# A change to a kernel

A Trainium2 kernel in Tile for eight cores. Each change is traced through the code before it is run; then its result is given, and at the end why.

## The inputs

From the reference program:

~~~python
kernel_name = 'mk_prb_d1_jaxref_r2_24aaca'
_drawn_inputs = setup_float32
def setup_float32(seed: int=0):
    np.random.seed(seed)
    _w = jnp.asarray
    def _L0_attn_setup():
        import jax, jax.numpy as jnp
        import numpy as np
        EMB = 512
        HEADS = 16
        HEAD_DIM = EMB // HEADS
        key = jax.random.key(0)
        ks = jax.random.split(key, 5)
        B, N = (2, 1024)
        x = jax.random.normal(ks[0], (B, N, EMB), dtype=jnp.float32)
        lim_qkv = 1.0 / np.sqrt(EMB)
        qkv_w = jax.random.uniform(ks[1], (3 * EMB, EMB), minval=-lim_qkv, maxval=lim_qkv, dtype=jnp.float32)
        qkv_b = jax.random.uniform(ks[2], (3 * EMB,), minval=-lim_qkv, maxval=lim_qkv, dtype=jnp.float32)
        proj_w = jax.random.uniform(ks[3], (EMB, EMB), minval=-lim_qkv, maxval=lim_qkv, dtype=jnp.float32)
        proj_b = jax.random.uniform(ks[4], (EMB,), minval=-lim_qkv, maxval=lim_qkv, dtype=jnp.float32)
        return {'x': x, 'qkv_w': qkv_w, 'qkv_b': qkv_b, 'proj_w': proj_w, 'proj_b': proj_b}
    _L0_attn_in = _L0_attn_setup()
    def _L0_ffn_setup():
        import jax, jax.numpy as jnp
        import numpy as np
        TOP_K = 2
        key = jax.random.key(0)
        ks = jax.random.split(key, 6)
        B, S, D, E = (8, 2048, 512, 8)
        s = 1.0 / np.sqrt(D)
        return {'x': jax.random.normal(ks[0], (B, S, D), dtype=jnp.float32), 'Wr': jax.random.normal(ks[1], (D, E), dtype=jnp.float32) * s, 'br': jnp.zeros((E,), dtype=jnp.float32), 'W1': jax.random.normal(ks[2], (E, D, D), dtype=jnp.float32) * s, 'b1': jnp.zeros((E, D), dtype=jnp.float32), 'W2': jax.random.normal(ks[3], (E, D, D), dtype=jnp.float32) * s, 'b2': jnp.zeros((E, D), dtype=jnp.float32)}
    _L0_ffn_in = _L0_ffn_setup()
    _d = {'L0_attn_x': _L0_attn_in['x'], 'L0_attn_qkv_w': _L0_attn_in['qkv_w'], 'L0_attn_qkv_b': _L0_attn_in['qkv_b'], 'L0_attn_proj_w': _L0_attn_in['proj_w'], 'L0_attn_proj_b': _L0_attn_in['proj_b'], 'L0_ffn_Wr': _L0_ffn_in['Wr'], 'L0_ffn_br': _L0_ffn_in['br'], 'L0_ffn_W1': _L0_ffn_in['W1'], 'L0_ffn_b1': _L0_ffn_in['b1'], 'L0_ffn_W2': _L0_ffn_in['W2'], 'L0_ffn_b2': _L0_ffn_in['b2']}
    _x0 = _d['L0_attn_x']
    _d['L0_attn_x'] = jax.random.normal(jax.random.fold_in(jax.random.key(0), 1), (4, 2048, 512), dtype=_x0.dtype)
    del _x0
    return _d
def setup_float32(seed=0):
    import zlib
    import numpy as np
    out = dict(_drawn_inputs(seed))
    spreads = {'L0_ffn_br': (0.0, 0.1), 'L0_ffn_b1': (0.0, 0.1), 'L0_ffn_b2': (0.0, 0.1)}
    factors = {'L0_attn_qkv_w': 3.531, 'L0_attn_qkv_b': 4.175, 'L0_attn_proj_b': 3.037}
    for name, (base, spread) in spreads.items():
        noise = np.random.default_rng([zlib.crc32(name.encode()), seed]).standard_normal(out[name].shape)
        drawn = base * np.exp(spread * noise) if base else spread * noise
        out[name] = jnp.asarray(drawn.astype(out[name].dtype))
    for name, factor in factors.items():
        out[name] = (out[name] * factor).astype(out[name].dtype)
    return out
def setup_inputs():
    return {k: jnp.asarray(v).astype(jnp.bfloat16) for k, v in setup_float32(0).items()}
~~~

## The kernel

This version passes the check below.

~~~python
import concourse.bass as bass
import concourse.tile as tile
from contextlib import ExitStack
from concourse import masks, mybir
F32 = mybir.dt.float32
BF16 = mybir.dt.bfloat16
I32 = mybir.dt.int32
U32 = mybir.dt.uint32
AF = mybir.ActivationFunctionType
ALU = mybir.AluOpType
AX = mybir.AxisListType
ACT = mybir.EngineType.Activation
PE = mybir.EngineType.PE
DVE = mybir.EngineType.DVE
PSUM = bass.MemoryType.PSUM
D = 512
OWN = 1024
QC = 256
EPS = 1e-5
SCALE = 32 ** -0.5
GAMMA = 70.0
def input_shard_spec():
    return {"L0_attn_x": (("core_a", "core_b"), None, None)}
def kernel(tc: tile.TileContext, ins: dict, outs: list) -> None:
    nc = tc.nc
    ins = {k: v[tuple(slice(None) for _ in v.shape)] for k, v in ins.items()}
    x = ins["L0_attn_x"]
    qkv_w, qkv_b = ins["L0_attn_qkv_w"], ins["L0_attn_qkv_b"]
    proj_w, proj_b = ins["L0_attn_proj_w"], ins["L0_attn_proj_b"]
    Wr, br = ins["L0_ffn_Wr"], ins["L0_ffn_br"]
    W1, b1 = ins["L0_ffn_W1"], ins["L0_ffn_b1"]
    W2, b2 = ins["L0_ffn_W2"], ins["L0_ffn_b2"]
    out = outs[0][:, :, :].flatten_outer_dims()
    pid = nc.sync.partition_id()
    half = pid % 2
    base_own = nc.sync.snap(half * OWN)
    base_oth = nc.sync.snap(OWN - half * OWN)
    with ExitStack() as st:
        st.enter_context(tc.manual_schedule(engines={PE, ACT, DVE}))
        const = st.enter_context(tc.tile_pool(name="const", bufs=1))
        work = st.enter_context(tc.tile_pool(name="work", bufs=2))
        lnp = st.enter_context(tc.tile_pool(name="lnp", bufs=3))
        pp = st.enter_context(tc.tile_pool(name="pp", bufs=4))
        pap = st.enter_context(tc.tile_pool(name="pap", bufs=4))
        shp = st.enter_context(tc.tile_pool(name="shp", bufs=1))
        qp = st.enter_context(tc.tile_pool(name="qp", bufs=6))
        xt = [const.tile([128, 2, D], BF16, name=f"x{i}") for i in range(4)]
        xt += [shp.tile([128, 2, D], BF16, name=f"x{i}", offset=16 * 1024 + (i - 4) * 2048) for i in range(4, 8)]
        def load_x(eng, i, bases):
            src = x[0, bass.ds(bases[i // 4] + (i % 4) * 256, 256), :]
            eng.dma_start(out=xt[i][:], in_=src.rearrange("(t p) d -> p t d", p=128))
        qw_v = qkv_w.rearrange("(b p) d -> p b d", p=128)
        wraw = shp.tile([128, 12, D], BF16, name="wraw", offset=0)
        praw = shp.tile([128, 4, D], BF16, name="praw", offset=12 * 1024)
        bases = [base_own, base_oth]
        nc.scalar.dma_start(out=wraw[:, 4, :], in_=qw_v[:, 4, :])
        for i in range(8):
            load_x(nc.sync, i, bases)
        epst = const.tile([128, 1], F32, name="epst")
        nc.gpsimd.memset(epst[:], EPS)
        warm = const.tile([128, 1], F32, name="warm")
        nc.scalar.activation(warm[:], epst[:], AF.Sqrt)
        ident = const.tile([128, 128], BF16, name="ident")
        masks.make_identity(nc, ident[:])
        qb = const.tile([128, 12], BF16, name="qb")
        nc.scalar.dma_start(out=qb[:], in_=qkv_b.rearrange("(b p) -> p b", p=128))
        nc.scalar.dma_start(out=wraw[:, 0, :], in_=qw_v[:, 0, :])
        for b in (8, 9):
            nc.scalar.dma_start(out=wraw[:, b, :], in_=qw_v[:, b, :])
        bvb = const.tile([128, D], BF16, name="bvb")
        nc.scalar.dma_start(out=bvb[:], in_=qkv_b[1024:1536].unsqueeze(0).broadcast_to([128, D]))
        x0r = const.tile([1, D], BF16, name="x0r")
        nc.sync.dma_start(out=x0r[:], in_=x[0, 0:1, :])
        x0c = const.tile([128, 4], BF16, name="x0c")
        nc.sync.dma_start(out=x0c[:], in_=x[0, 0, :].rearrange("(k p) -> p k", p=128))
        wr = const.tile([128, 4, 8], BF16, name="wr")
        nc.sync.dma_start(out=wr[:], in_=Wr.rearrange("(k p) e -> p k e", p=128))
        brr = const.tile([1, 8], BF16, name="brr")
        nc.sync.dma_start(out=brr[:], in_=br.unsqueeze(0))
        for g in range(1, 4):
            for part in range(3):
                if part < 2 or g > 1:
                    nc.sync.dma_start(out=wraw[:, part * 4 + g, :], in_=qw_v[:, part * 4 + g, :])
        nc.sync.dma_start(out=praw[:], in_=proj_w.rearrange("(b p) d -> p b d", p=128))
        onesb = const.tile([128, 128], BF16, name="onesb")
        nc.gpsimd.memset(onesb[:], 1.0)
        halves = const.tile([128, 32], BF16, name="halves")
        nc.gpsimd.memset(halves[:], 0.5)
        selr = const.tile([128, 128], BF16, name="selr")
        nc.gpsimd.memset(selr[:], 0.0)
        blk = const.tile([128, 128], BF16, name="blk")
        nc.gpsimd.memset(blk[:], 0.0)
        for j in range(4):
            nc.gpsimd.memset(selr[32 * j:32 * j + 1, :], 1.0)
            nc.gpsimd.memset(blk[32 * j:32 * j + 32, 32 * j:32 * j + 32], 1.0)
        sel3 = const.tile([3, 128], BF16, name="sel3")
        nc.gpsimd.memset(sel3[:], 1.0)
        nc.gpsimd.memset(sel3[0:1, :], 2.0)
        qbf = const.tile([128, 8], F32, name="qbf")
        xnT = [const.tile([128, 4, 256], BF16, name=f"xnT{i}") for i in range(8)]
        xn, mvs, sds = {}, {}, {}
        def ln_stats(i):
            st6 = lnp.tile([128, 2, 6], F32, name="st6")
            mvs[i] = lnp.tile([128, 2, 2], F32, name="mv")
            sds[i] = lnp.tile([128, 2], F32, name="sd")
            for t in range(2):
                nc.vector.bn_stats(st6[:, t, :], xt[i][:, t, :])
                nc.vector.bn_aggr(mvs[i][:, t, :], st6[:, t, :])
        def ln_sqrt(i):
            nc.scalar.activation(sds[i][:], mvs[i][:, :, 1], AF.Sqrt, bias=epst[:])
        def ln_apply(i):
            rs = lnp.tile([128, 2], F32, name="rs")
            nm = lnp.tile([128, 2], F32, name="nm")
            nc.vector.reciprocal(rs[:], sds[i][:])
            nc.vector.scalar_tensor_tensor(nm[:], mvs[i][:, :, 0], -1.0, rs[:], op0=ALU.mult, op1=ALU.mult)
            xn[i] = lnp.tile([128, 2, D], BF16, name="xn")
            nc.gpsimd.tensor_scalar(xn[i][:, 0, :], xt[i][:, 0, :], rs[:, 0:1], nm[:, 0:1], op0=ALU.mult, op1=ALU.add)
            nc.gpsimd.tensor_scalar(xn[i][:, 1, :], xt[i][:, 1, :], rs[:, 1:2], nm[:, 1:2], op0=ALU.mult, op1=ALU.add)
        def transpose_pair(ps, i):
            for t in range(2):
                for k in range(4):
                    nc.tensor.transpose(ps[:, k, t * 128:t * 128 + 128], xn[i][:, t, k * 128:k * 128 + 128], ident[:])
            yield
            nc.scalar.copy(xnT[i][:], ps)
        wT = const.tile([128, 12, 4, 128], BF16, name="wT")
        pT = const.tile([128, 4, D], BF16, name="pT")
        def w_transpose(ps, blks, cp):
            ps = ps.rearrange("p (j k c) -> p j k c", j=2, k=4)
            for j, b in enumerate(blks):
                for k in range(4):
                    nc.tensor.transpose(ps[:, j, k, :], wraw[:, b, k * 128:k * 128 + 128], ident[:])
            yield
            for j, b in enumerate(blks):
                cp(wT[:, b], ps[:, j])
        def p_transpose(ps, k0):
            ps = ps.rearrange("p (k c) -> p k c", k=2)
            for k in range(2):
                for b in range(4):
                    nc.tensor.transpose(ps[:, k, b * 128:b * 128 + 128], praw[:, b, (k0 + k) * 128:(k0 + k) * 128 + 128], ident[:])
            yield
            nc.vector.tensor_copy(pT[:, k0:k0 + 2, :], ps)
        QT, CR, sqq = {}, {}, {}
        KT = [[const.tile([128, 512], BF16, name=f"KT{g}_{i}") for i in range(4)] for g in range(4)]
        V = [[const.tile([128, 2, 256], BF16, name=f"V{g}_{i}") for i in range(8)] for g in range(2)]
        kmx = [const.tile([128, 8], F32, name=f"kmx{g}") for g in range(4)]
        k2 = [const.tile([128, 1], F32, name=f"k2_{g}") for g in range(4)]
        sqk = {}
        def q_proj(ps, c, g):
            for k in range(4):
                nc.tensor.matmul(ps, wT[:, g, k, :], xnT[c][:, k, :], start=k == 0, stop=k == 3)
            yield
            QT[c, g] = qp.tile([128, QC], BF16, name="QT")
            nc.vector.tensor_scalar(QT[c, g][:], ps, qbf[:, g:g + 1], None, op0=ALU.add)
            sqq[c, g] = work.tile([128, QC], BF16, name="sqq")
            nc.gpsimd.tensor_tensor(sqq[c, g][:], QT[c, g][:], QT[c, g][:], op=ALU.mult)
        def q_shift(ps, c, g):
            nc.tensor.matmul(ps, blk[:], sqq[c, g][:], start=True, stop=True)
            yield
            b = work.tile([128, QC], F32, name="qn")
            nc.vector.tensor_scalar(b[:], ps, k2[g][:], None, op0=ALU.mult)
            nc.vector.tensor_scalar(b[:].bitcast(I32), b[:].bitcast(I32), 1, None, op0=ALU.logical_shift_right)
            nc.vector.tensor_scalar(b[:].bitcast(I32), b[:].bitcast(I32), float(0x1FC00100), None, op0=ALU.add)
            CR[c, g] = qp.tile([128, QC], BF16, name="CR")
            nc.vector.tensor_scalar(CR[c, g][:], b[:], -1.01 / SCALE, GAMMA / SCALE, op0=ALU.mult, op1=ALU.add)
        def k_proj(ps, g, i, on_act=False):
            for k in range(4):
                nc.tensor.matmul(ps, wT[:, 4 + g, k, :], xnT[i][:, k, :], start=k == 0, stop=k == 3)
            yield
            dst = KT[g][i // 2][:, (i % 2) * 256:(i % 2) * 256 + 256]
            if on_act:
                nc.scalar.activation(dst, ps, AF.Identity, bias=qbf[:, 4 + g:5 + g])
            else:
                nc.vector.tensor_scalar(dst, ps, qbf[:, 4 + g:5 + g], None, op0=ALU.add)
            if not on_act:
                k_sq(g, i)
        def k_sq(g, i):
            dst = KT[g][i // 2][:, (i % 2) * 256:(i % 2) * 256 + 256]
            sqk[g, i] = work.tile([128, 256], BF16, name="sqk", bufs=4)
            nc.gpsimd.tensor_tensor(sqk[g, i][:], dst, dst, op=ALU.mult)
        def k_norm(ps, g, i):
            nc.tensor.matmul(ps, blk[:], sqk[g, i][:], start=True, stop=True)
            yield
            nc.vector.tensor_reduce(kmx[g][:, i:i + 1], ps, op=ALU.max, axis=AX.X)
            if i == 7:
                k_max(g)
        def k_max(g):
            nc.vector.tensor_reduce(k2[g][:], kmx[g][:], op=ALU.max, axis=AX.X)
            nc.vector.tensor_scalar(k2[g][:], k2[g][:], SCALE * SCALE, None, op0=ALU.mult)
        def v_proj(ps, gp, i, on_act=False):
            ps = ps.rearrange("p (t c) -> p t c", t=2)
            w = wT[:, 8 + 2 * gp:10 + 2 * gp].rearrange("p g k c -> p k g c")
            for t in range(2):
                for k in range(4):
                    nc.tensor.matmul(ps[:, t, :].rearrange("p (g c) -> p g c", g=2), xnT[i][:, k, t * 128:t * 128 + 128], w[:, k],
                                     start=k == 0, stop=k == 3)
            yield
            if on_act:
                nc.scalar.copy(V[gp][i][:], ps)
                nc.gpsimd.tensor_tensor(V[gp][i][:], V[gp][i][:], bvb[:, gp * 256:gp * 256 + 256].unsqueeze(1).broadcast_to([128, 2, 256]),
                                        op=ALU.add)
                return
            nc.vector.tensor_tensor(V[gp][i][:], ps, bvb[:, gp * 256:gp * 256 + 256].unsqueeze(1).broadcast_to([128, 2, 256]),
                                    op=ALU.add)
        def routing(ps):
            st6 = const.tile([1, 6], F32, name="r_st")
            mv = const.tile([1, 2], F32, name="r_mv")
            rs = const.tile([1, 1], F32, name="r_rs")
            nc.vector.bn_stats(st6[:], x0r[:])
            nc.vector.bn_aggr(mv[:], st6[:])
            nc.scalar.activation(rs[:], mv[:, 1:2], AF.Sqrt, bias=epst[0:1, :])
            nc.vector.reciprocal(rs[:], rs[:])
            for k in range(4):
                nc.tensor.matmul(ps[0:1, 0:8], x0c[:, k:k + 1], wr[:, k, :], start=k == 0, stop=k == 3)
            for k in range(4):
                nc.tensor.matmul(ps[0:1, 8:16], onesb[:, 0:1], wr[:, k, :], start=k == 0, stop=k == 3)
            yield
            d = const.tile([1, 16], F32, name="r_d")
            nc.vector.tensor_copy(d[:], ps[0:1, 0:16])
            t1 = const.tile([1, 8], F32, name="r_t1")
            nc.vector.tensor_scalar(t1[:], d[:, 8:16], mv[:, 0:1], None, op0=ALU.mult)
            nc.vector.tensor_tensor(t1[:], d[:, 0:8], t1[:], op=ALU.subtract)
            nc.vector.tensor_scalar(t1[:], t1[:], rs[:], None, op0=ALU.mult)
            sc = const.tile([1, 8], F32, name="r_sc")
            nc.vector.tensor_tensor(sc[:], t1[:], brr[:], op=ALU.add)
            mx = const.tile([1, 8], F32, name="r_mx")
            ix = const.tile([1, 8], U32, name="r_ix")
            nc.vector.max(mx[:], sc[:])
            nc.vector.max_index(ix[:], mx[:], sc[:])
            load_experts(ix)
        w1t = [const.tile([128, 4, D], BF16, name=f"w1_{e}") for e in range(2)]
        w2t = [const.tile([128, 4, D], BF16, name=f"w2_{e}") for e in range(2)]
        b1t = [const.tile([128, 4], BF16, name=f"b1_{e}") for e in range(2)]
        b1f = [const.tile([128, 4], F32, name=f"b1f_{e}") for e in range(2)]
        brow = const.tile([3, D], BF16, name="brow")
        def load_experts(ix):
            nc.sync.dma_start(out=brow[0:1, :], in_=proj_b.unsqueeze(0))
            rr = [nc.sync.value_load(ix[0:1, e:e + 1], min_val=0, max_val=7) for e in range(2)]
            for e in range(2):
                nc.sync.dma_start(out=w1t[e][:], in_=W1[bass.ds(rr[e], 1), :, :].rearrange("o (k p) f -> p (o k) f", p=128))
                nc.sync.dma_start(out=b1t[e][:], in_=b1[bass.ds(rr[e], 1), :].rearrange("o (k p) -> p (o k)", p=128))
            for e in range(2):
                nc.sync.dma_start(out=w2t[e][:], in_=W2[bass.ds(rr[e], 1), :, :].rearrange("o (k p) f -> p (o k) f", p=128))
                nc.sync.dma_start(out=brow[1 + e:2 + e, :], in_=b2[bass.ds(rr[e], 1), :])
        HT = [const.tile([128, 2, 2, 4, 128], BF16, name=f"HT{c}") for c in range(4)]
        def ffn1(ps, e, h2, c):
            ps = ps.rearrange("p (h t q) -> p h t q", h=2, t=2)
            if h2 == 0 and c == 0:
                nc.vector.tensor_copy(b1f[e][:], b1t[e][:])
            for h in range(2):
                hb = 2 * h2 + h
                for k in range(4):
                    nc.tensor.matmul(ps[:, h].rearrange("p t q -> p (t q)"), w1t[e][:, k, hb * 128:hb * 128 + 128], xnT[c][:, k, :],
                                     start=k == 0, stop=k == 3)
            yield
            for h in range(2):
                hb = 2 * h2 + h
                nc.vector.tensor_scalar(HT[c][:, :, e, hb, :], ps[:, h], b1f[e][:, hb:hb + 1], None, op0=ALU.add)
        def gelu(c):
            sl = HT[c][:].rearrange("p a b c d -> p (a b c d)")
            nc.scalar.activation(sl, sl, AF.Gelu)
        def res(c, t):
            return HT[c][:, t].rearrange("p a b c -> p (a b c)").bitcast(F32)
        def ffn2(ps, c, t, part):
            if part == 0:
                nc.tensor.matmul(ps, sel3[:], brow[:], start=True, stop=False)
            for k in range(4):
                nc.tensor.matmul(ps, HT[c][:, t, part, k, :], w2t[part][:, k, :], start=False, stop=part == 1 and k == 3)
            yield
            if part == 1:
                nc.vector.scalar_tensor_tensor(res(c, t), ps, 0.5, xt[c][:, t, :], op0=ALU.mult, op1=ALU.add)
        OT = [const.tile([128, 4, QC], BF16, name=f"OT{c}") for c in range(4)]
        T2 = const.tile([128, QC], F32, name="T2")
        nc.gpsimd.memset(T2[:], 0.0)
        Pt, PA, S = {}, {}, {}
        def qk(n, c, g, i):
            S[n] = [psS.tile([128, 2, 512], F32, name="S") for _ in range(2)]
            for j in range(4):
                sl = slice(32 * j, 32 * j + 32)
                nc.tensor.matmul(S[n][j // 2][:, j % 2, :].rearrange("p (b q) -> p b q", b=2), selr[sl, :],
                                 CR[c, g][sl, :].unsqueeze(1).broadcast_to([32, 2, QC]),
                                 start=True, stop=False, skip_group_check=True)
            for kb in range(2):
                for j in range(4):
                    sl = slice(32 * j, 32 * j + 32)
                    o = (i % 2) * 256 + kb * 128
                    nc.tensor.matmul(S[n][j // 2][:, j % 2, kb * 256:kb * 256 + 256], KT[g][i // 2][sl, o:o + 128],
                                     QT[c, g][sl, :], start=False, stop=True, skip_group_check=True)
        def expo(n):
            Pt[n] = pp.tile([128, 4, 2, QC], BF16, name="P")
            for h in range(2):
                nc.scalar.activation(Pt[n][:, 2 * h:2 * h + 2].rearrange("p j b q -> p j (b q)"), S[n][h][:], AF.Exp, scale=SCALE)
        def padd(n):
            PA[n] = pap.tile([128, 4, QC], BF16, name="PA")
            nc.vector.tensor_tensor(PA[n][:], Pt[n][:, :, 0, :], Pt[n][:, :, 1, :], op=ALU.add)
        def av(n, g, i, acc):
            for kb in range(2):
                for j in range(4):
                    nc.tensor.matmul(acc[32 * j:32 * j + 32, 0:256], V[g // 2][i][:, kb, (g % 2) * 128 + 32 * j:(g % 2) * 128 + 32 * j + 32],
                                     Pt[n][:, j, kb, :], start=i == 0 and kb == 0, stop=i == 7 and kb == 1, skip_group_check=True)
        def sums(n, i, acc):
            for j in range(4):
                nc.tensor.matmul(acc[32 * j:32 * j + 32, 256:512], halves[:], PA[n][:, j, :],
                                 start=False, stop=i == 7, skip_group_check=True)
        def attn_end(c, g, acc, last=False):
            asb = work.tile([128, 2, QC], F32, name="asb")
            rec = work.tile([128, QC], F32, name="rec")
            nc.vector.tensor_scalar(asb[:, 1, :], acc[:, 256:512], 1e-36, None, op0=ALU.max)
            nc.vector.tensor_copy(asb[:, 0, :], acc[:, 0:256])
            for h in range(2):
                sl = slice(h * 128, h * 128 + 128)
                nc.vector.reciprocal(rec[:, sl], asb[:, 1, sl])
                (nc.vector if last else nc.gpsimd).tensor_tensor(OT[c][:, g, sl], asb[:, 0, sl], rec[:, sl], op=ALU.mult)
            nc.gpsimd.tensor_tensor(T2[:], T2[:], rec[:], op=ALU.add)
        mine = {}
        def proj(ps, c, t):
            if t == 0:
                mine[c] = work.tile([128, 2, D], BF16, name="mine")
            for k in range(4):
                nc.tensor.matmul(ps, OT[c][:, k, t * 128:t * 128 + 128], pT[:, k, :], start=k == 0, stop=k == 3)
            yield
            nc.vector.scalar_tensor_tensor(mine[c][:, t, :], ps, 0.5, res(c, t), op0=ALU.mult, op1=ALU.add)
        def emit_out(c):
            ev = shp.tile([128, 8, 2 * D], BF16, name=f"ev{c}", offset=(c % 2) * 16 * 1024)
            with tc.collective(replica_groups=[list(range(8))], shared_outs=[ev[:]], sems=1) as cc:
                (recv,) = cc.sems
                inc = cc.remote_dma_broadcast_einops(ev[:], mine[c][:].rearrange("p t d -> p (t d)"), remote_sem=recv,
                                                     repeat="R p f -> S p R f")
                cc.wait_inc(recv, inc, acquire=[ev[:]])
            for r in range(8):
                dst = out[r * OWN + c * 256:r * OWN + c * 256 + 256, :].rearrange("(t p) d -> p t d", p=128)
                nc.sync.dma_start(out=dst, in_=ev[:, r, :].rearrange("p (t d) -> p t d", t=2))
        NV = 8
        with tc.tile_pool(name="ps0", bufs=1, space=PSUM) as ps0:
            def run(*gens):
                for gen in gens:
                    next(gen)
                for gen in gens:
                    next(gen, None)
            def tl(name, shape=(128, 256), dt=F32, bufs=1):
                return ps0.tile(list(shape), dt, name=name, bufs=bufs)[:]
            run(w_transpose(tl("w", [128, 1024], BF16), [4], nc.scalar.copy))
            for i in range(13):
                if i < 8:
                    ln_stats(i)
                if 1 <= i < 9:
                    ln_apply(i - 1)
                if 4 <= i < 12:
                    k_sq(0, i - 4)
                if 5 <= i:
                    run(k_norm(tl("N", bufs=1), 0, i - 5))
                if 2 <= i < 10:
                    run(transpose_pair(tl("x", [128, 4, 256], BF16, 2), i - 2))
                if 3 <= i < 11:
                    run(k_proj(tl("K", bufs=2), 0, i - 3, on_act=True))
                if i < 8:
                    ln_sqrt(i)
                if i == 1:
                    nc.vector.tensor_copy(qbf[:], qb[:, 0:8])
                    run(w_transpose(tl("w", [128, 1024], BF16), [0, 8], nc.scalar.copy))
                if i == 3:
                    run(q_proj(tl("N", bufs=1), 0, 0))
                if i == 4:
                    run(w_transpose(tl("w", [128, 1024], BF16), [9], nc.scalar.copy))
                if i == 9:
                    rt = routing(tl("R", [1, 512]))
                    next(rt)
                    nc.scalar.activation(warm[:], epst[:], AF.Exp)
                if 5 <= i and i - 5 < NV:
                    run(v_proj(tl("V", [128, 512]), 0, i - 5, on_act=True))
            run(q_shift(tl("N", bufs=1), 0, 0))
            next(rt, None)
        psS = st.enter_context(tc.tile_pool(name="psS", bufs=3, space=PSUM, reuse_waits="tile"))
        psB = st.enter_context(tc.tile_pool(name="psB", bufs=1, space=PSUM, reuse_waits="tile"))
        bank = [psB.tile([128, 512], F32, name=f"bk{i}") for i in range(2)]
        work_q = []
        def add(due, cost, half, fn, *a):
            work_q.append((due, cost, half, fn, a))
        def h_w(bk, blks):
            return w_transpose(bk.bitcast(BF16), blks, nc.vector.tensor_copy)
        def h_p(bk, k0):
            return p_transpose(bk.bitcast(BF16), k0)
        f1 = [(e, h2, c) for e in range(2) for h2 in range(2) for c in range(4)]
        def add_q(c, g):
            add(g * 4 + c, 530, True, q_proj, c, g)
            add(g * 4 + c, 130, True, q_shift, c, g)
        for i in range(NV, 8):
            add(0, 1050, False, v_proj, 0, i)
        for g in range(3):
            add_q(1, g)
            add(4 * g + 2, 530, False, h_w, (4 + g + 1, g + 1))
            add_q(2, g)
            add_q(3, g)
            fill = []
            if g == 0:
                fill += [(260, False, h_w, (10, 11))]
            if g < 2:
                fill += [(1050, False, v_proj, 1, i) for i in range(4 * g, 4 * g + 4)]
            n1 = (5, 6, 5)[g]
            fill += [(1050, False, ffn1) + t for t in f1[:n1]]
            f1 = f1[n1:]
            if g == 2:
                fill += [(530, False, h_p, 0), (530, False, h_p, 2)]
            seq = []
            for i in range(9):
                if i >= 1:
                    seq.append((130, True, k_norm, g + 1, i - 1))
                if i < 8:
                    seq.append((530, True, k_proj, g + 1, i))
            due = 4 * g + 4 if g < 2 else 10
            fill = [(4 * g + 4 if f[2] is not ffn1 else due, *f) for f in fill]
            seq = [(4 * g + 4, *f) for f in seq]
            while seq or fill:
                m = 2 if len(seq) % 2 == 0 else 1
                for w in seq[:m] + fill[:1]:
                    add(*w)
                seq, fill = seq[m:], fill[1:]
            add_q(0, g + 1)
        for c in range(1, 4):
            add_q(c, 3)
        N = 128
        order = [(c, g, i) for g in range(4) for c in range(4) for i in range(8)]
        acc_of = lambda n: bank[(n // 8) % 2]
        qk(0, *order[0])
        credit, CT = 0, 700
        work_q.sort(key=lambda w: w[0])
        issued = {}
        pend = []
        def run_items(n, force=False):
            bk = bank[(n // 8 + (n % 8 > 1)) % 2]
            gens, h, total = [], 0, 0
            while h < 2:
                for w in work_q:
                    due, cost, half, fn, a = w
                    if pend and a != pend[0]:
                        continue
                    if fn in (k_norm, q_shift) and issued.get(a, -9) > n - 2:
                        continue
                    if fn is ffn2 and not pend and n % 8 == 1 and not force:
                        continue
                    break
                else:
                    break
                if h and (half is not True or total + cost > 700):
                    break
                work_q.remove(w)
                if fn is ffn2:
                    pend[:] = [(a[0], a[1], 1)] if a[2] == 0 else []
                if half is None:
                    fn(*a)
                    continue
                gen = fn(bk[:, h * 256:h * 256 + 256] if half else bk[:], *a)
                next(gen)
                gens.append(gen)
                if fn in (k_proj, q_proj):
                    issued[a] = n
                total += cost
                h += 1 if half else 2
            for gen in gens:
                next(gen, None)
            return total
        for n in range(N + 4):
            u, i = n // 8, n % 8
            if n == 80:
                for c in range(4):
                    gelu(c)
                for c in range(4):
                    for t in range(2):
                        for part in range(2):
                            add(12 + c, 1050 + 260 * (part == 0), False, ffn2, c, t, part)
                work_q.sort(key=lambda w: w[0])
            if n < N:
                expo(n)
            if 1 <= n <= N:
                padd(n - 1)
            if n % 2 == 0 and n >= 2:
                for m in (n - 2, n - 1):
                    if m < N:
                        av(m, order[m][1], order[m][2], acc_of(m))
                for m in (n - 3, n - 2):
                    if 0 <= m < N:
                        sums(m, order[m][2], acc_of(m))
                        if order[m][2] == 7:
                            c, g, _ = order[m]
                            attn_end(c, g, acc_of(m), last=m == N - 1)
                            if g == 3 and c < 3:
                                work_q[0:0] = [(0, 1050, False, proj, (c, 0)), (0, 1050, False, proj, (c, 1)), (0, 0, None, emit_out, (c,))]
            if n < N:
                left, pace = 0, 0
                for w in work_q:
                    left += w[1]
                    if w[0] > u:
                        pace = max(pace, left / max(1, (w[0] - u) * 8 - i))
                credit = min(credit + pace, 2500)
                if work_q and i != 2 and (credit > (0 if i % 2 else CT) or work_q[0][0] <= u):
                    credit -= run_items(n)
                if i == 7:
                    while work_q and work_q[0][0] <= u + 1:
                        print("forced", u, work_q[0][3].__name__)
                        issued.clear()
                        credit -= run_items(n, True)
            if n + 1 < N:
                qk(n + 1, *order[n + 1])
        while work_q:
            issued.clear()
            run_items(N - 1, True)
        for t in range(2):
            for _ in proj(bank[t][:], 3, t):
                pass
        emit_out(3)
~~~

## The check

Each version is built for the chip and then run in the instruction-level simulator with its race detector on. The run must end, and the outputs must be finite and agree with the reference within bounds. A version can fail by a data race, a semaphore race, a deadlock, NaN or inf, wrong values, a read of memory that it has not written, or a refusal by the build. The simulator fills memory that was never written with NaN and refuses most reads of bytes that still belong to an earlier tile. Tile gives a tile its slot at its first write; tiles of one tag take their slots in the order in which the code first writes them, while other ready work may be reordered; a deadlock over slots is found when the kernel is built. The race detector takes semaphore waits and drains, with what follows from them, as order. Queue order serves between TensorE's matmuls and transposes, except in the row-tile case below; on another engine it does not order a compute instruction's write after an earlier compute instruction's read, whatever the distance. It also counts as data races, when nothing orders them, two engines on one PSUM bank and 32-partition quadrant, reads included; two matmuls from different row tiles of one tiling mode into one bank and quadrant; and two Pool instructions in which different Q7 cores both read or both write the same 16 partitions, the cores being counted from each operand's start partition. A wait on an engine's compute instruction covers its earlier compute instructions. Most reads of SBUF or PSUM bytes last written under another tensor's name are refused, padding included.

## Change 1, to the kernel above

~~~diff
--- before.py
+++ after.py
@@ -35,6 +35,7 @@
     half = pid % 2
     base_own = nc.sync.snap(half * OWN)
     base_oth = nc.sync.snap(OWN - half * OWN)
+    partner = nc.s_assert_within(nc.sync.snap(pid + 1 - half * 2), 0, 7)
     with ExitStack() as st:
         st.enter_context(tc.manual_schedule(engines={PE, ACT, DVE}))
         const = st.enter_context(tc.tile_pool(name="const", bufs=1))
@@ -140,8 +141,9 @@
             yield
             nc.vector.tensor_copy(pT[:, k0:k0 + 2, :], ps)
         QT, CR, sqq = {}, {}, {}
-        KT = [[const.tile([128, 512], BF16, name=f"KT{g}_{i}") for i in range(4)] for g in range(4)]
-        V = [[const.tile([128, 2, 256], BF16, name=f"V{g}_{i}") for i in range(8)] for g in range(2)]
+        KW = 1026
+        KT = [const.tile([128, 2, KW], BF16, name=f"KT{g}") for g in range(4)]
+        V = [const.tile([128, 2, 4, 2, 256], BF16, name=f"V{g}") for g in range(2)]
         kmx = [const.tile([128, 8], F32, name=f"kmx{g}") for g in range(4)]
         k2 = [const.tile([128, 1], F32, name=f"k2_{g}") for g in range(4)]
         sqk = {}
@@ -151,8 +153,8 @@
             yield
             QT[c, g] = qp.tile([128, QC], BF16, name="QT")
             nc.vector.tensor_scalar(QT[c, g][:], ps, qbf[:, g:g + 1], None, op0=ALU.add)
-            sqq[c, g] = work.tile([128, QC], BF16, name="sqq")
-            nc.gpsimd.tensor_tensor(sqq[c, g][:], QT[c, g][:], QT[c, g][:], op=ALU.mult)
+            sqq[c, g] = work.tile([128, QC], BF16, name="sqq", bufs=3)
+            nc.vector.tensor_tensor(sqq[c, g][:], QT[c, g][:], QT[c, g][:], op=ALU.mult)
         def q_shift(ps, c, g):
             nc.tensor.matmul(ps, blk[:], sqq[c, g][:], start=True, stop=True)
             yield
@@ -166,25 +168,42 @@
             for k in range(4):
                 nc.tensor.matmul(ps, wT[:, 4 + g, k, :], xnT[i][:, k, :], start=k == 0, stop=k == 3)
             yield
-            dst = KT[g][i // 2][:, (i % 2) * 256:(i % 2) * 256 + 256]
+            dst = KT[g][:, i // 4, (i % 4) * 256:(i % 4) * 256 + 256]
             if on_act:
                 nc.scalar.activation(dst, ps, AF.Identity, bias=qbf[:, 4 + g:5 + g])
             else:
                 nc.vector.tensor_scalar(dst, ps, qbf[:, 4 + g:5 + g], None, op0=ALU.add)
             if not on_act:
-                k_sq(g, i)
-        def k_sq(g, i):
-            dst = KT[g][i // 2][:, (i % 2) * 256:(i % 2) * 256 + 256]
+                k_sq(g, i, nc.vector)
+        def k_sq(g, i, eng):
+            dst = KT[g][:, i // 4, (i % 4) * 256:(i % 4) * 256 + 256]
             sqk[g, i] = work.tile([128, 256], BF16, name="sqk", bufs=4)
-            nc.gpsimd.tensor_tensor(sqk[g, i][:], dst, dst, op=ALU.mult)
+            eng.tensor_tensor(sqk[g, i][:], dst, dst, op=ALU.mult)
         def k_norm(ps, g, i):
             nc.tensor.matmul(ps, blk[:], sqk[g, i][:], start=True, stop=True)
             yield
             nc.vector.tensor_reduce(kmx[g][:, i:i + 1], ps, op=ALU.max, axis=AX.X)
-            if i == 7:
-                k_max(g)
+            if g == 0 and i == 7:
+                nc.vector.tensor_reduce(k2[g][:], kmx[g][:], op=ALU.max, axis=AX.X)
+                nc.vector.tensor_scalar(k2[g][:], k2[g][:], SCALE * SCALE, None, op0=ALU.mult)
+            if g > 0 and i == 3:
+                nc.vector.tensor_reduce(kf(g, 0), kmx[g][:, 0:4], op=ALU.max, axis=AX.X)
+        def kf(g, h):
+            return KT[g][:, h, 1024:1026].bitcast(F32)
+        def gather(src, name, n):
+            buf = shp.tile([128, 8, n], BF16, name=name, offset=16 * 1024)
+            with tc.collective(replica_groups=[list(range(8))], shared_outs=[buf[:]], sems=1) as cc:
+                (recv,) = cc.sems
+                inc = cc.remote_dma_broadcast_einops(buf[:], src, remote_sem=recv, repeat="R p f -> S p R f")
+                cc.wait_inc(recv, inc, acquire=[buf[:]])
+            return buf[:, bass.ds(partner, 1), :].rearrange("p o f -> p (o f)")
+        def k_share(g):
+            nc.sync.dma_start(out=KT[g][:, 1, :], in_=gather(KT[g][:, 0, :], f"kb{g}", KW))
+        def v_share(r):
+            f = lambda h: V[1][:, h, 2 * r:2 * r + 2].rearrange("p a b c -> p (a b c)")
+            nc.sync.dma_start(out=f(1), in_=gather(f(0), f"vb{r}", 1024))
         def k_max(g):
-            nc.vector.tensor_reduce(k2[g][:], kmx[g][:], op=ALU.max, axis=AX.X)
+            nc.vector.tensor_tensor(k2[g][:], kf(g, 0), kf(g, 1), op=ALU.max)
             nc.vector.tensor_scalar(k2[g][:], k2[g][:], SCALE * SCALE, None, op0=ALU.mult)
         def v_proj(ps, gp, i, on_act=False):
             ps = ps.rearrange("p (t c) -> p t c", t=2)
@@ -195,11 +214,11 @@
                                      start=k == 0, stop=k == 3)
             yield
             if on_act:
-                nc.scalar.copy(V[gp][i][:], ps)
-                nc.gpsimd.tensor_tensor(V[gp][i][:], V[gp][i][:], bvb[:, gp * 256:gp * 256 + 256].unsqueeze(1).broadcast_to([128, 2, 256]),
+                nc.scalar.copy(V[gp][:, i // 4, i % 4], ps)
+                nc.gpsimd.tensor_tensor(V[gp][:, i // 4, i % 4], V[gp][:, i // 4, i % 4], bvb[:, gp * 256:gp * 256 + 256].unsqueeze(1).broadcast_to([128, 2, 256]),
                                         op=ALU.add)
                 return
-            nc.vector.tensor_tensor(V[gp][i][:], ps, bvb[:, gp * 256:gp * 256 + 256].unsqueeze(1).broadcast_to([128, 2, 256]),
+            nc.vector.tensor_tensor(V[gp][:, i // 4, i % 4], ps, bvb[:, gp * 256:gp * 256 + 256].unsqueeze(1).broadcast_to([128, 2, 256]),
                                     op=ALU.add)
         def routing(ps):
             st6 = const.tile([1, 6], F32, name="r_st")
@@ -282,8 +301,8 @@
             for kb in range(2):
                 for j in range(4):
                     sl = slice(32 * j, 32 * j + 32)
-                    o = (i % 2) * 256 + kb * 128
-                    nc.tensor.matmul(S[n][j // 2][:, j % 2, kb * 256:kb * 256 + 256], KT[g][i // 2][sl, o:o + 128],
+                    o = (i % 4) * 256 + kb * 128
+                    nc.tensor.matmul(S[n][j // 2][:, j % 2, kb * 256:kb * 256 + 256], KT[g][sl, i // 4, o:o + 128],
                                      QT[c, g][sl, :], start=False, stop=True, skip_group_check=True)
         def expo(n):
             Pt[n] = pp.tile([128, 4, 2, QC], BF16, name="P")
@@ -295,7 +314,7 @@
         def av(n, g, i, acc):
             for kb in range(2):
                 for j in range(4):
-                    nc.tensor.matmul(acc[32 * j:32 * j + 32, 0:256], V[g // 2][i][:, kb, (g % 2) * 128 + 32 * j:(g % 2) * 128 + 32 * j + 32],
+                    nc.tensor.matmul(acc[32 * j:32 * j + 32, 0:256], V[g // 2][:, i // 4, i % 4, kb, (g % 2) * 128 + 32 * j:(g % 2) * 128 + 32 * j + 32],
                                      Pt[n][:, j, kb, :], start=i == 0 and kb == 0, stop=i == 7 and kb == 1, skip_group_check=True)
         def sums(n, i, acc):
             for j in range(4):
@@ -345,7 +364,7 @@
                 if 1 <= i < 9:
                     ln_apply(i - 1)
                 if 4 <= i < 12:
-                    k_sq(0, i - 4)
+                    k_sq(0, i - 4, nc.gpsimd)
                 if 5 <= i:
                     run(k_norm(tl("N", bufs=1), 0, i - 5))
                 if 2 <= i < 10:
@@ -387,33 +406,26 @@
             add(0, 1050, False, v_proj, 0, i)
         for g in range(3):
             add_q(1, g)
-            add(4 * g + 2, 530, False, h_w, (4 + g + 1, g + 1))
-            add_q(2, g)
-            add_q(3, g)
-            fill = []
+            ks = 4 * g + 2
+            add(ks, 530, False, h_w, (4 + g + 1, g + 1))
+            fill = [(1050, False, ffn1) + t for t in f1[:8]]
+            f1 = f1[8:]
             if g == 0:
-                fill += [(260, False, h_w, (10, 11))]
-            if g < 2:
-                fill += [(1050, False, v_proj, 1, i) for i in range(4 * g, 4 * g + 4)]
-            n1 = (5, 6, 5)[g]
-            fill += [(1050, False, ffn1) + t for t in f1[:n1]]
-            f1 = f1[n1:]
+                fill[0:0] = [(260, False, h_w, (10, 11))] + [(1050, False, v_proj, 1, i) for i in range(4)]
             if g == 2:
                 fill += [(530, False, h_p, 0), (530, False, h_p, 2)]
-            seq = []
-            for i in range(9):
-                if i >= 1:
-                    seq.append((130, True, k_norm, g + 1, i - 1))
-                if i < 8:
-                    seq.append((530, True, k_proj, g + 1, i))
-            due = 4 * g + 4 if g < 2 else 10
-            fill = [(4 * g + 4 if f[2] is not ffn1 else due, *f) for f in fill]
-            seq = [(4 * g + 4, *f) for f in seq]
-            while seq or fill:
-                m = 2 if len(seq) % 2 == 0 else 1
-                for w in seq[:m] + fill[:1]:
-                    add(*w)
-                seq, fill = seq[m:], fill[1:]
+            for i in range(4):
+                add(ks, 530, True, k_proj, g + 1, i)
+            add_q(2, g)
+            for i in range(4):
+                add(ks, 130, True, k_norm, g + 1, i)
+            add(ks, 0, None, k_share, g + 1)
+            add_q(3, g)
+            for j, w in enumerate(fill):
+                add(4 * g + 4, *w)
+                if g == 0 and j in (2, 4):
+                    add(4 * g + 4, 0, None, v_share, j // 2 - 1)
+            add(4 * g + 4, 0, None, k_max, g + 1)
             add_q(0, g + 1)
         for c in range(1, 4):
             add_q(c, 3)
@@ -423,44 +435,57 @@
         qk(0, *order[0])
         credit, CT = 0, 700
         work_q.sort(key=lambda w: w[0])
-        issued = {}
-        pend = []
+        issued, pend = {}, []
+        def ready(n, w, force):
+            due, cost, half, fn, a = w
+            if pend:
+                return fn is ffn2 and a == pend[0]
+            if fn is ffn2:
+                return a[2] == 0 and (force or n % 8 != 1)
+            if fn is k_norm:
+                return (k_proj, a) in issued and (force or issued[k_proj, a] < n)
+            if fn is q_shift:
+                return (q_proj, a) in issued and (a[1] == 0 or (k_max, (a[1],)) in issued) and (force or issued[q_proj, a] < n)
+            if fn is q_proj:
+                return sum(f is q_proj and (q_shift, b) not in issued for f, b in issued) < 2
+            if fn is k_share:
+                return all((k_norm, (a[0], i)) in issued for i in range(4))
+            if fn is v_share:
+                return all((v_proj, (1, 2 * a[0] + i)) in issued for i in range(2))
+            if fn is k_max:
+                return (k_share, a) in issued and (force or issued[k_share, a] < n - 9)
+            return True
         def run_items(n, force=False):
             bk = bank[(n // 8 + (n % 8 > 1)) % 2]
-            gens, h, total = [], 0, 0
+            gens, h, total, now = [], 0, 0, []
             while h < 2:
-                for w in work_q:
-                    due, cost, half, fn, a = w
-                    if pend and a != pend[0]:
-                        continue
-                    if fn in (k_norm, q_shift) and issued.get(a, -9) > n - 2:
-                        continue
-                    if fn is ffn2 and not pend and n % 8 == 1 and not force:
-                        continue
+                w = next((w for w in work_q if ready(n, w, force)), None)
+                if w is None:
                     break
-                else:
-                    break
-                if h and (half is not True or total + cost > 700):
+                due, cost, half, fn, a = w
+                if h and (half is not True or total + cost > 1100):
                     break
                 work_q.remove(w)
+                if half is None:
+                    fn(*a)
+                    issued[fn, a] = n
+                    continue
                 if fn is ffn2:
                     pend[:] = [(a[0], a[1], 1)] if a[2] == 0 else []
-                if half is None:
-                    fn(*a)
-                    continue
                 gen = fn(bk[:, h * 256:h * 256 + 256] if half else bk[:], *a)
                 next(gen)
                 gens.append(gen)
-                if fn in (k_proj, q_proj):
-                    issued[a] = n
+                now.append((fn, a))
                 total += cost
                 h += 1 if half else 2
             for gen in gens:
                 next(gen, None)
+            for f in now:
+                issued[f] = n
             return total
         for n in range(N + 4):
             u, i = n // 8, n % 8
-            if n == 80:
+            if n == 64:
                 for c in range(4):
                     gelu(c)
                 for c in range(4):
@@ -491,17 +516,15 @@
                     if w[0] > u:
                         pace = max(pace, left / max(1, (w[0] - u) * 8 - i))
                 credit = min(credit + pace, 2500)
-                if work_q and i != 2 and (credit > (0 if i % 2 else CT) or work_q[0][0] <= u):
+                if work_q and i != 2 and (credit > (0 if i % 2 else CT) or work_q[0][0] <= u or (pend and i == 1)):
                     credit -= run_items(n)
                 if i == 7:
                     while work_q and work_q[0][0] <= u + 1:
                         print("forced", u, work_q[0][3].__name__)
-                        issued.clear()
                         credit -= run_items(n, True)
             if n + 1 < N:
                 qk(n + 1, *order[n + 1])
         while work_q:
-            issued.clear()
             run_items(N - 1, True)
         for t in range(2):
             for _ in proj(bank[t][:], 3, t):
~~~

### Trace

1. The diff in order, no judgement.
- `partner` is a new sync register, asserted within 0 to 7.
- `KT` becomes four tiles [128,2,1026] and `V` two tiles [128,2,4,2,256].
- `sqq` gets `bufs=3`; `sqq` and later `sqk` squares move to VectorE.
- `k_proj`, `k_sq`, `v_proj`, `qk`, `av` are reindexed by `i // 4, i % 4`.
- `k_norm` at `i == 3` stores a maximum in `kf(g, 0)`.
- `gather`, `k_share`, `v_share` are new: buffers at `shp` offset 16 KiB, one collective each, then a sync DMA into half 1.
- `k_max` combines two halves.
- Queue: four k_proj per group, new None items, `ready`, pair limit 1100, gelu at n == 64, a run at i == 1 when `pend`.

2. Which tokens does the partner hold? `base_own = half * OWN`, `base_oth = OWN - half * OWN`. pid 2: half 0, partner 3; pid 3: half 1, partner 2. The partner's tiles 0..3 are this core's 4..7 in order. `f(1)` for r=0 fills slots 0,1 of half 1, which are i=4,5, from the partner's i=0,1. The mapping agrees; core r's output rows `r * OWN` fit the same pairing.

3. Layout of `kf`: row h starts at byte 2052h, so the fp32 lies at 2048 or 4100, both multiples of 4, and row length 2052 elements is even for the bitcast. `k_share` sends all 1026 columns. Columns 0..1023 come from k_proj 0..3, and 1024..1025 from the `kf(g, 0)` write. KT[0]'s tail is never written, but no line reads it, since sharing starts at g=1. `k_max` inputs start on the same partition, in SBUF, which suits VectorE.

4. Can k_share be emitted before its bytes? `ready` asks for `(k_norm, (g, i))` for i 0..3 in `issued`, and `issued[f] = n` is set after the generators finish. Within a run the generators finish in order, so kmx columns 0..2 precede the reduce at i=3. v_share needs both v_proj results in the same way; j=2 gives r=0 and j=4 gives r=1. Closed.

5. Is half 1 written, in code order, before `qk` reads it? Group 1 first appears at qk(32), emitted at n=31. At n=31, u=3, the forced loop empties everything due <= 4: k_share (2), v_shares, k_max, q_proj and q_shift (0,1) (4). av first reads V[1] at m=64, far later. Groups 2 and 3: forced at n=63 and 95 for dues 8 and 12. Tile then gives the matmuls the DMA wait.

6. Could the forced loop spin? A blocked q_proj needs two unshifted ones; their q_shift needs k_max, which under force needs only k_share, which needs k_norm, which needs k_proj, always ready. A pending ffn2 makes only part 1 ready, and it is in the queue. Every call finds something.

7. Slots of `sqq`: `ready` counts `issued`, not `now`. With one unshifted, two q_proj can start in one run (530+530 <= 1100), giving three live. Bufs is 3, and at three the next is refused until fewer than two remain. Exact fit.

8. Slots of `QT` (6): at i == 1 ffn2 part 0 is refused, so later q_proj are picked early. Worst, near n=73: (1,2) current, (2,2), (3,2), then (0,3), (1,3), (2,3) unshifted: six. A seventh needs four unshifted, which step 7 forbids, or shifts after k_max, which lies more than nine steps after k_share. By n=81 (1,2) has had its last qk. `CR` holds no more. `sqk`: four per group, and the k_norm items precede the next group's k_proj in the queue.

9. ffn2 across the bank change: `bk` stays one bank from i=2 of u to i=1 of u+1. Part 0 is refused at i=1 unless forced, forced calls occur at i=7 (bank kept), and `(pend and i == 1)` forces part 1 before the switch. At n=8u the av work is in bank (u-1)%2 while pend sits in u%2. `pend` blocks proj and every None item. Thus no other `start=True`, which the Trainium skill's PSUM page says clears the bank's bits, cuts the group.

10. gelu at n=64: f1 has 16 entries, eight due 4 and eight due 8; the forced loop at n=63 issues the rest. The ffn2 items join afterwards. proj(c) enters at u=13+c after ffn2(c), due 12+c, has been forced at u=11+c. h_p, due 12, is done at n=95.

11. Paired k_proj: two halves of one bank; both matmul groups finish issuing before either VectorE read, and each group has stopped before the next start. Squares on VectorE read SBUF only; Tile orders producer and consumer.

12. The gather buffers: 8*1026*2 = 16416 bytes at 16384, end 32800; earlier occupants are x4..x7 (16 to 24 KiB), later ones vb0, vb1, kb2, kb3, ev1, ev3. Can a peer write before x4..x7 or an old buffer has been read? Every buffer is named in `shared_outs`, as is `ev`, whose second use at one offset also needs peers to hold off. The collective signals peers ready after the old readers; for the gather buffers these are ln_stats and ln_apply, then the sync copy. `wait_inc(..., acquire=[buf[:]])` precedes the copy, which reads the partner's block, written under the same name. The order of collectives is identical on all cores, and no k_share depends on a later one. One semaphore each, nine collectives; how names are reused is not printed.

13. Legality of the copy: source [128, n] at a register offset in the free dimension, partitions in dimension 0 with 128 rows; the Trainium skill's DMA page warns only of later dimensions stepping partitions, which does not occur here. A 2052-byte run has no stated restriction there.

14. Space in bytes: const 121184, shp 32800, work 15872, lnp 6720, pp 16384, pap 8192, qp 6144; sum 207296. The skill's figure is about 208 KiB, leaving about 5,500. PSUM pools are untouched.

15. Weighing: no certain fault was found. The riskiest access is the sync copy out of the remotely written buffer at a moving offset, closed by `cc.wait_inc(recv, inc, acquire=[buf[:]])` and `shared_outs`. Remaining doubt is in semaphore handling across the extra collectives. A pass is the forecast.

Verdict before the run: it passes the check (chance of passing: 73 in 100).

### Result

The version passed the check.

## Why change 1 passed

A near version deadlocked:

~~~text
concourse.bass_interp.DeadlockException: Deadlock detected!
Tile sqq_3930 (needed by I-3931, InstTensorTensor from kernel.py::157) is waiting for a slot of tag 'sqq' (without tag= or offset=, a tile's tag is its name) of pool 'work' (bufs=2); all of that tag's slots are held by sqq_3895, sqq_3926.
If the tiles on a line above must be live at the same time, raise bufs= for their tag or give some of them another tag.
Core 0, ins I-3950, InstTensorTensor from kernel.py::313 deadlocked waiting for instruction I-3931, InstTensorTensor from kernel.py::157 to start in instruction I-3950
[cut]
~~~

From that version to this one:

~~~diff
--- before.py
+++ after.py
@@ -142,5 +142,5 @@
             nc.vector.tensor_copy(pT[:, k0:k0 + 2, :], ps)
         QT, CR, sqq = {}, {}, {}
-        KW = 1028
+        KW = 1026
         KT = [const.tile([128, 2, KW], BF16, name=f"KT{g}") for g in range(4)]
         V = [const.tile([128, 2, 4, 2, 256], BF16, name=f"V{g}") for g in range(2)]
@@ -154,5 +154,5 @@
             QT[c, g] = qp.tile([128, QC], BF16, name="QT")
             nc.vector.tensor_scalar(QT[c, g][:], ps, qbf[:, g:g + 1], None, op0=ALU.add)
-            sqq[c, g] = work.tile([128, QC], BF16, name="sqq")
+            sqq[c, g] = work.tile([128, QC], BF16, name="sqq", bufs=3)
             nc.vector.tensor_tensor(sqq[c, g][:], QT[c, g][:], QT[c, g][:], op=ALU.mult)
         def q_shift(ps, c, g):
@@ -447,4 +447,6 @@
             if fn is q_shift:
                 return (q_proj, a) in issued and (a[1] == 0 or (k_max, (a[1],)) in issued) and (force or issued[q_proj, a] < n)
+            if fn is q_proj:
+                return sum(f is q_proj and (q_shift, b) not in issued for f, b in issued) < 2
             if fn is k_share:
                 return all((k_norm, (a[0], i)) in issued for i in range(4))
@@ -515,5 +517,5 @@
                         pace = max(pace, left / max(1, (w[0] - u) * 8 - i))
                 credit = min(credit + pace, 2500)
-                if work_q and i != 2 and (credit > (0 if i % 2 else CT) or work_q[0][0] <= u):
+                if work_q and i != 2 and (credit > (0 if i % 2 else CT) or work_q[0][0] <= u or (pend and i == 1)):
                     credit -= run_items(n)
                 if i == 7:
~~~

The place most likely to break is the life of `sqq`. For groups 1 to 3, `q_shift` is now held back until `(k_max, (a[1],))` is in `issued`, and unforced `k_max` needs `issued[k_share, a] < n - 9`. During that delay the queue can pick further `q_proj` items, and each writes a new `sqq` that only its own `q_shift` releases.

The near version had two slots and no limit. Its message shows `sqq_3930` needed by I-3931 while `sqq_3895` and `sqq_3926` held both. VectorE is in `manual_schedule`, so its code order is fixed. I-3950 is `padd` (line 313, just above `def av`) and stood behind I-3931, as did all later VectorE work. TensorE's `sums`, which read `PA`, then hold back any later `q_shift` matmul that would free a slot. The message does not name the (c, g) pairs.

Two lines close this. `sum(f is q_proj and (q_shift, b) not in issued for f, b in issued) < 2` admits a `q_proj` only with at most one unshifted recorded. One run can start two, since `issued` is filled after the generators, so the most live is three, which `bufs=3` holds exactly. Every first half of a run precedes its second halves, so a shift's matmul is emitted before a new `sqq` write.

The kernel before the change had two slots too, but its `q_shift` waited only for `issued.get(a, -9) > n - 2` to clear, with no `k_max` gate. The rule comes from the code and the message.

On a chip. No chip run of this version is shown, and a pass in the simulator leaves that open.

The trace in hindsight. The forecast was right. Step 7 decided it: it found the peak of three live `sqq` and matched it to the three slots, the very tag on which the near version deadlocked.

One sentence of step 13 is too strong: the DMA page does not warn "only" of later dimensions stepping partitions, but also of a pattern that runs past its tensor inside a partition. The copy stays inside `buf` because `partner` is asserted within 0 to 7 and `buf` has eight blocks. The space sum recounts to 207296 bytes with tiles padded to 32 bytes, about 5,500 below about 212,800.

Step 8's worst case of six `QT` is a sketch of the pacing, not a run of it; the pass settles it for this schedule. Step 12's "signals peers ready after the old readers" guesses at the builder; the pass bears it out in the simulator. `cc.wait_inc` itself only declares the count, and `acquire=[buf[:]]` makes the later copy wait for it. The doubt in step 15 about semaphores across the extra collectives is likewise settled for the checker.

To carry over. When a change makes the releasing step of a rotating tile wait for something later (here `q_shift` for `k_max`), count how many producers the queue may start meanwhile, including two in one run, against the tag's `bufs`.
